# Attention block with feed-forward network and FP4-quantised gating over 16 batches

A Trainium2 kernel in Tile, and a series of changes to it. Each change is traced through the code, then its result is given.

The kernel runs 64 steps, one for each of 16 batches and four head groups, and four trailing steps that finish the last batch. A step computes the attention of one head group in six bursts of `maxima` and `weights`, and between bursts `Work` spends a budget on pieces of other stages: the projections of the next batch, and the output projection and the second feed-forward layer of the previous one. Each step also quantises and multiplies one token tile of the gate network. `InOrder` keeps the instructions of `pe`, and inside the loop those of `dve`, in the order in which the code traces them; readers of some PSUM banks wait in `later` until `caught_up` traces them. Data dependences follow the trace order, and a tile that reuses a slot waits for the accesses of the tile that held it.

## The inputs

The reference program's inputs, by name, type and shape:

~~~text
L0_attn_x: float32 [16, 512, 256]
L0_attn_v_w: float32 [256, 256]
L0_attn_v_b: float32 [256]
L0_attn_out_w: float32 [256, 256]
L0_attn_out_b: float32 [256]
L0_attn_qmod_w: float32 [256, 16]
L0_attn_qmod_b: float32 [16]
L0_attn_kmod_w: float32 [256, 16]
L0_attn_kmod_b: float32 [16]
L0_attn_gate_w: float32 [256, 256]
L0_attn_gate_b: float32 [256]
L0_attn_mod_w: float32 [256, 128]
L0_attn_mod_b: float32 [128]
L0_attn_mod_basis: float32 [8, 16, 16]
L0_attn_freqs: float32 [16, 16, 8, 2]
L0_attn_amps: float32 [16, 16, 8]
L0_attn_phases: float32 [16, 16, 8]
L0_attn_cq_w: float32 [256, 128]
L0_attn_ck_w: float32 [256, 128]
L0_attn_ffn_w1: float32 [256, 1024]
L0_attn_ffn_b1: float32 [1024]
L0_attn_ffn_w2: float32 [1024, 256]
L0_attn_ffn_b2: float32 [256]
L0_attn_ln1_g: float32 [256]
L0_attn_ln1_b: float32 [256]
L0_attn_ln2_g: float32 [256]
L0_attn_ln2_b: float32 [256]
L0_ffn_w_gate: float32 [704, 256]
L0_ffn_w_up: float32 [704, 256]
L0_ffn_w_down: float32 [256, 704]
~~~

## The kernel

This version passes the check below. Parts that the changes do not touch are left out, as marked.

~~~python
import math
from contextlib import ExitStack
import numpy as np
import concourse.bass as bass
import concourse.tile as tile
from concourse import mybir
from concourse.masks import make_identity
from concourse._compat import with_exitstack
F32 = mybir.dt.float32
I32 = mybir.dt.int32
F32R = mybir.dt.float32r
AF = mybir.ActivationFunctionType
ALU = mybir.AluOpType
AX = mybir.AxisListType
PSUM = bass.MemoryType.PSUM
DRAM = bass.MemoryType.DRAM
B, S, D = 16, 512, 256
H, M, W, R = 16, 16, 8, 8
HD = D // H
I_FF = 704
D_FF = 4 * D
ALPHA, MIX, STEP_A = 3.0, 0.15, 6.0
P = 128
NT = S // P
NC = D // P
CR = 8
SLOT = 32
VS = HD + 1
KS = 4 * CR + 4
KM = KS + 2
RV = 640
NEG = -1.0e30
LN_EPS = 1e-5
ROUND = 12582912.0
TURN = 6.283185
LEVEL = 6291456.0
EXPONENT = 0x7F800000
UNDER = 1.0 + 2.0**-22
@with_exitstack
def tile_block(ctx: ExitStack, tc: tile.TileContext, a: dict, pos: bass.AP, win: bass.AP, out: bass.AP):
    nc = tc.nc
    in_order = mybir.DependencyInfo(mybir.DependencyClass.NoSync, mybir.DependencyReason.DATA)
    class InOrder:
        def __init__(self, engine, fixed):
            self.engine, self.fixed, self.last = engine, fixed, None
        def follow(self, i):
            if self.fixed:
                if self.last is not None:
                    tc.add_manual_dep(i.ins, self.last.name, in_order, reason="order of an engine")
                self.last = i.ins
            return i
        def __getattr__(self, name):
            op = getattr(self.engine, name)
            return lambda *args, **kw: self.follow(op(*args, **kw))
    pe, dve = InOrder(nc.tensor, True), InOrder(nc.vector, False)
    def row_to_partitions(pool, src, n, name, eng=None):
        t = pool.tile([P, n], F32, name=name, tag=name)
        (eng or nc.sync).dma_start(out=t, in_=src.partition_broadcast(P))
        return t
    keep = ctx.enter_context(tc.tile_pool(name="keep", bufs=1))
    dram = ctx.enter_context(tc.tile_pool(name="scratch", bufs=1, space=DRAM))
    rstd = [keep.tile([P, NT], F32, name=f"rs{b}", tag=f"rs{b}") for b in range(B)]
    nmr = [keep.tile([P, NT], F32, name=f"nmr{b}", tag=f"nmr{b}") for b in range(B)]
    ident = keep.tile([P, P], F32, name="ident", tag="ident")
    make_identity(nc, ident)
    mhalf = keep.tile([P, NT], F32, name="mhalf", tag="mhalf")
    nc.gpsimd.memset(mhalf, -0.5)
    rv = dram.tile([B, H, RV], F32, name="rv", tag="rv")
    sb = ctx.enter_context(tc.tile_pool(name="sb", bufs=1))
    ps_m = ctx.enter_context(tc.tile_pool(name="ps_m", bufs=1, space=PSUM))
    ps_s = ctx.enter_context(tc.tile_pool(name="ps_s", bufs=1, space=PSUM))
    ps_c = ctx.enter_context(tc.tile_pool(name="ps_c", bufs=1, space=PSUM))
    ps = ctx.enter_context(tc.tile_pool(name="ps", bufs=3, space=PSUM))
    def load_x(b, t=None):
        if t is None:
            t = sb.tile([P, NT, D + 2], F32, name=f"x_{b}", tag="x", bufs=2)
        nc.sync.dma_start(out=t[:, :, :D], in_=a["x"][b].rearrange("(t p) d -> p t d", p=P))
        return t
    def statistics(mv, src):
        st = sb.tile([P, nc.vector.BN_STATS_DIM], F32, name="st", tag="st", bufs=2)
        dve.bn_stats(st, src)
        dve.bn_aggr(mv, st)
    def inverse_deviation(rs, var):
        nc.gpsimd.tensor_scalar(rs, var, LN_EPS, None, ALU.add)
        nc.gpsimd.tensor_tensor(rs, rs, mhalf[:, : rs.shape[1]], ALU.pow)
    def statistics_of(b, x):
        for t in range(NT):
            statistics(x[:, t, D : D + 2], x[:, t, :D])
        inverse_deviation(rstd[b], x[:, :, D + 1])
        nc.gpsimd.tensor_scalar(nmr[b], x[:, :, D], -1.0, None, ALU.mult)
        nc.gpsimd.tensor_tensor(nmr[b], nmr[b], rstd[b], ALU.mult)
    def layernorm(src, mean, rs, gain, bias):
        dve.scalar_tensor_tensor(src, src, mean, gain, ALU.subtract, ALU.mult)
        dve.scalar_tensor_tensor(src, src, rs, bias, ALU.mult, ALU.add)
    x_first = load_x(0)
    FR = 2 * 32 + H
    pos_sb = sb.tile([FR, S], F32, name="pos_sb", tag="ct0")
    fr = sb.tile([FR, M * W], F32, name="fr", tag="xqT")
    fr2 = sb.tile([H, M * W, 2], F32, name="fr2", tag="sl", bufs=2)
# ... lines 100 to 105 left out
    wq = keep.tile([P, NC, P], F32, name="wq", tag="wq")
    wk = keep.tile([P, NC, P], F32, name="wk", tag="wk")
    wm = keep.tile([P, NC, 64], F32, name="wm", tag="wm")
    m_bias = keep.tile([64, 1], F32, name="m_bias", tag="m_bias")
    wv = keep.tile([P, NC, D], F32, name="wv", tag="wv")
    wo = keep.tile([P, NC, D], F32, name="wo", tag="wo")
# ... lines 112 to 119 left out
    NF = D_FF // P
    w1 = keep.tile([P, NC, D_FF], F32, name="w1", tag="w1")
    w2 = keep.tile([P, NF, D], F32, name="w2", tag="w2")
    fb1 = keep.tile([P, NF], F32, name="fb1", tag="fb1")
    sums = keep.tile([P, P], F32R, name="sums", tag="sums")
    rows = keep.tile([P, 3, D], F32R, name="rows", tag="rows")
    NI = (I_FF + P - 1) // P
    i_rows = [min(P, I_FF - i * P) for i in range(NI)]
    wgT = keep.tile([P, NC, I_FF], F32, name="wgT", tag="wgT")
    wuT = keep.tile([P, NC, I_FF], F32, name="wuT", tag="wuT")
    wdT = keep.tile([P, NI, D], F32, name="wdT", tag="wdT")
    v_aug = [keep.tile([P, NT, H, VS], F32, name=f"va{i}", tag=f"va{i}") for i in range(2)]
    def fp4_stages(dst, src, n, width):
        nb = width // 16
        widest = 2 * D if width <= 2 * D else I_FF
        def temporary(name, columns):
            return sb.tile([P, widest // columns], F32, name=f"{name}{widest}", tag=f"{name}{widest}")[
                :n, : width // columns
            ]
        amax, scale, inv = (temporary(x, 16) for x in ("amax", "scale", "inv"))
        def blocks(t):
            return t.rearrange("p (n k) -> p n k", k=16)
        def per_block(t):
            return t.unsqueeze(2).to_broadcast([n, nb, 16])
# ... lines 144 to 149 left out
        m = sb.tile([P, I_FF], F32, name="m", tag="m")[:n, :width]
        dve.tensor_scalar(m.bitcast(I32), dst.bitcast(I32), EXPONENT, None, ALU.bitwise_and)
        dve.tensor_scalar(m, m, 1.0, LEVEL, ALU.max, ALU.mult)
        yield
        dve.tensor_tensor(dst, dst, m, ALU.add)
        yield
        dve.tensor_tensor(dst, dst, m, ALU.subtract)
        nc.gpsimd.tensor_tensor(blocks(dst), blocks(dst), per_block(scale), ALU.mult)
    def fp4(dst, src, n, width):
        for _ in fp4_stages(dst, src, n, width):
            pass
    def bank(name):
        return ps.tile([P, 512], F32, name=name, tag="mm")
    mm = pe.matmul
    def turn(dst, src, one=ident):
        pe.transpose(dst, src, one)
    mask = sb.tile([P, S], F32, name="mask", tag="mask")
# ... lines 167 to 171 left out
    q_d = [dram.tile([H, KS, S], F32, name=f"q_d{i}", tag=f"q_d{i}") for i in range(2)]
    k_d = [dram.tile([H, KM, S], F32, name=f"k_d{i}", tag=f"k_d{i}") for i in range(2)]
    units = sb.tile([2 * H, S], F32, name="units", tag="junk")
# ... lines 175 to 179 left out
    cp = ps_c.tile([P, S], F32, name="cp", tag="cp")
    dve.memset(cp, 0.0)
    xns, vas, gates = {}, {}, {}
    later = []
    def caught_up():
        while later:
            later.pop(0)()
    SHARED = (((0, 0),), ((1, 0), (3, 384)), ((2, 0),))
    def biased(acc, i, lhs, rhs):
        mm(acc, sums, rows[:, i, :], start=True, stop=False)
        for c in range(len(lhs)):
            mm(acc, lhs[c], rhs[c], start=False, stop=(c == len(lhs) - 1))
    def project(b, x):
        xn = sb.tile([P, NT, D], F32, name=f"xn_{b}", tag="xn", bufs=3)
        xns[b] = xn
        for t in range(NT):
            nc.scalar.activation(
                xn[:, t, :], x[:, t, :D], AF.Identity, bias=nmr[b][:, t : t + 1], scale=rstd[b][:, t : t + 1]
            )
        xnT = sb.tile([P, NC, S], F32, name=f"xnT_{b}", tag="xnT")
        for c in range(NC):
# ... lines 201 to 203 left out
            if b == 0:
                nc.scalar.activation(xnT[:, c, :], tp, AF.Copy, accum_out=pooled_first[:, c : c + 1])
            else:
                nc.scalar.copy(xnT[:, c, :], tp)
            yield 0.43
        def halves(name, tag):
            return tuple(
                sb.tile([P, S], F32R, name=f"{name}_{half}_{b}", tag=t, bufs=n)
                for half, t, n in (("hi", "hi", 2), ("lo", tag, 1))
            )
        def split(acc, hi, lo, flip, scale, bias, places):
            step = slice(None, None, -1) if flip else slice(None)
            if bias is None:
                nc.scalar.activation(hi[:, step], acc, AF.Copy, scale=scale)
                op, by = ALU.mult, scale
            else:
                nc.scalar.activation(hi[:, step], acc, AF.Identity, bias=bias)
                op, by = ALU.add, bias
            def rest():
                dve.scalar_tensor_tensor(lo[:, step], acc, by, hi[:, step].bitcast(F32), op, ALU.subtract)
                for half, to in zip((hi, lo), places):
                    for place in to:
                        nc.sync.dma_start(out=place, in_=half.bitcast(F32))
            later.append(rest)
        def projected(w, n):
            acc = bank(f"qk_{b}_{w.name}")
            for c in range(NC):
                mm(acc[:n], w[:, c, :], xnT[:, c, :], start=(c == 0), stop=(c == NC - 1))
            return acc
        qi, ki = q_d[b % 2], k_d[b % 2]
        def content(image, *which):
            return [image[:, CR * i : CR * (i + 1), :] for i in which]
        acc = projected(wq, P)
        split(acc, *halves("q", "hT" if b > 1 else "lo"), True, MIX / math.sqrt(8.0), None, (content(qi, 0, 1), content(qi, 2, 3)))
        yield 1.71
        acc = projected(wk, P)
        split(acc, *halves("k", "lo"), False, 1.0, None, (content(ki, 0, 2), content(ki, 1, 3)))
        yield 1.71
        acc = projected(wm, 64)
        hi, lo = halves("m", "lo")
        for p0, image, at, flip in ((0, qi, own, True), (32, ki, own + 2, False)):
            part = slice(p0, p0 + H)
            split(acc[part], hi[part], lo[part], flip, 1.0, m_bias[part, :], [[image[:, at + i, :]] for i in range(2)])
        yield 1.71
        va = v_aug[b % 2]
        vas[b] = va
        for t in range(NT):
            vp = bank(f"vp_{b}_{t}")
            biased(
                vp[:, :D], 0, [xnT[:, c, t * P : (t + 1) * P] for c in range(NC)], [wv[:, c, :] for c in range(NC)]
            )
            nc.scalar.copy(va[:, t, :, 0:HD], vp[:, :D].rearrange("p (h d) -> p h d", d=HD))
            yield 0.96
    def operands(b, g):
        qs, ks = [], []
        for pair in range(2):
            qT = sb.tile([P, S], F32R, name=f"qT_{b}_{g}_{pair}", tag="qT", bufs=4)
            kT = sb.tile([P, S], F32R, name=f"kT_{b}_{g}_{pair}", tag="kT", bufs=4)
            for i in range(2):
                h = 4 * g + 2 * pair + i
                nc.sync.dma_start(out=qT[64 * i : 64 * i + KS, :].bitcast(F32), in_=q_d[b % 2][h])
                nc.sync.dma_start(out=kT[64 * i : 64 * i + KM, :].bitcast(F32), in_=k_d[b % 2][h])
            qs.append(qT)
            ks.append(kT)
        mx = sb.tile([P, 4, NT], F32, name=f"mx_{b}_{g}", tag="mx", bufs=2)
        return qs, ks, mx
    def maxima(b, g, ops, step, pair):
        qs, ks, mx = ops
        acc = ps_m.tile([P, 2, S], F32, name=f"ms_{b}_{g}_{pair}_{step}", tag="ms")
        for t, at in SHARED[step]:
            n = S - t * P
            for i in range(2):
                p0 = 64 * i
                mm(
                    acc[:, i, at : at + n],
                    qs[pair][p0 : p0 + KS, t * P : (t + 1) * P],
                    ks[pair][p0 : p0 + KS, :n],
                    start=True,
                    stop=True,
                    skip_group_check=True,
                )
        for t, at in SHARED[step]:
            n = S - t * P
            for i in range(2):
                junk = sb.tile([P, S], F32, name=f"junk_{b}_{g}_{pair}_{i}_{t}", tag="junk")
                dve.tensor_tensor_reduce(
                    junk[:, :n], acc[:, i, at : at + n], mask[:, S - n :], 1.0, -3.0e38, ALU.add, ALU.max,
                    mx[:, 2 * pair + i, t : t + 1],
                )
    def subtracted(b, g, ops):
# ... lines 294 to 297 left out
        hi = sb.tile([n, P], F32R, name=f"mhi_{b}_{g}", tag="mhi")
        lo = sb.tile([n, P], F32R, name=f"mlo_{b}_{g}", tag="mlo")
        nc.scalar.activation(hi, mp[:n, :P], AF.Copy, scale=-1.0)
        dve.scalar_tensor_tensor(lo, mp[:n, :P], -1.0, hi.bitcast(F32), ALU.mult, ALU.subtract)
        for pair in range(2):
            for i, half in enumerate((hi, lo)):
                nc.sync.dma_start(
                    out=qs[pair][KS + i :: 64, :].bitcast(F32).rearrange("h (t p) -> h t p", p=P),
                    in_=half[2 * pair * NT : 2 * (pair + 1) * NT, :].bitcast(F32),
                )
    def table_of(b, g):
        table = sb.tile([P, 4, S], F32, name=f"table_{b}_{g}", tag="table", bufs=2)
        line = rv[b, 4 * g, :]
        nc.sync.dma_start(out=table, in_=bass.AP(line.tensor, line.offset, [[1, P], [RV, 4], [1, S]]))
        return table
    def weights(b, g, ops, table, where, step, pair):
        qs, ks, mx = ops
        width = sum(S - j * P for j, at in SHARED[step])
        if pair == 0:
            pr = sb.tile([P, 4, width], F32, name=f"pr_{b}_{g}_{step}", tag=f"pr{step}", bufs=2 if step == 0 else 1)
            for j, at in SHARED[step]:
                where[j] = pr[:, :, at : at + S - j * P]
            where[NT + step] = pr
        pr = where[NT + step]
        acc = ps_s.tile([P, 2, S], F32, name=f"ws_{b}_{g}_{pair}_{step}", tag="ws")
        for j, at in SHARED[step]:
            n = S - j * P
            for i in range(2):
                p0 = 64 * i
                mm(
                    acc[:, i, at : at + n],
                    ks[pair][p0 : p0 + KM, j * P : (j + 1) * P],
                    qs[pair][p0 : p0 + KM, :n],
                    start=True,
                    stop=True,
                    skip_group_check=True,
                )
        nc.scalar.activation(pr[:, 2 * pair : 2 * pair + 2, :], acc[:, :, :width], AF.Exp)
        mine = slice(2 * pair, 2 * pair + 2)
        for j, at in SHARED[step]:
            part = where[j][:, mine, :]
            nc.gpsimd.tensor_tensor(part, part, table[:, mine, j * P :], ALU.mult)
    def context(b, g, where):
        for j in range(NT):
            n = S - j * P
            for i in range(4):
                mm(
                    cp[SLOT * i : SLOT * i + VS, :n],
                    vas[b][:, j, 4 * g + i, :],
                    where[j][:, i, :],
                    start=(j == 0),
                    stop=(j == NT - 1),
                    skip_group_check=True,
                )
        ct = sb.tile([P, S], F32, name=f"ct_{b}_{g}", tag=f"ct{g}")
        nc.scalar.copy(ct[:, ::-1], cp)
        return ct
    def output(b, h, cts, half, mv):
        cTs = {}
        def normal(t):
            tp = bank(f"ctp_{b}_{t}").rearrange("p (h s) -> p h s", s=SLOT)
            for g in range(H // 4):
                turn(tp[:, 4 * g : 4 * g + 4, :].rearrange("p h s -> p (h s)"), cts[g][:, t * P : (t + 1) * P])
            rinv = sb.tile([P, H], F32, name=f"rinv_{b}_{t}", tag="rinv", bufs=2)
            dve.reciprocal(rinv, tp[:, :, HD])
            cx = sb.tile([P, H, HD], F32, name=f"cx_{b}_{t}", tag="cx", bufs=3)
            dve.tensor_tensor(cx, tp[:, :, 0:HD], rinv.unsqueeze(2).to_broadcast([P, H, HD]), ALU.mult)
            return cx.rearrange("p h d -> p (h d)")
        def turned(t, cx):
            t2 = bank(f"ct2_{b}_{t}")
            for c in range(NC):
                turn(t2[:, c * P : (c + 1) * P], cx[:, c * P : (c + 1) * P])
            cTs[t] = sb.tile([P, D], F32, name=f"cT_{b}_{t}", tag="cx", bufs=3)
            nc.scalar.copy(cTs[t], t2[:, :D])
        def product(t):
            op = bank(f"op_{b}_{t}")
            cT = cTs[t]
            biased(op[:, :D], 1, [cT[:, c * P : (c + 1) * P] for c in range(NC)], [wo[:, c, :] for c in range(NC)])
            later.append(lambda: add(t, op))
        def add(t, op):
            dve.tensor_tensor(h[:, t, :], op[:, :D], h[:, t, :], ALU.add)
            statistics(mv[:, t, :], h[:, t, :])
        first, second = 2 * half, 2 * half + 1
        cx = normal(first)
        yield 0.43
        cx2 = normal(second)
        yield 0.43
        turned(first, cx)
        yield 0.21
        turned(second, cx2)
        yield 0.21
        product(first)
        yield 0.96
        product(second)
        yield 0.96
    def normalised(b, h, half, mv):
        rs = sb.tile([P, 2], F32, name=f"rs1_{b}_{half}", tag="rs1")
        inverse_deviation(rs, mv[:, 2 * half : 2 * half + 2, 1])
        for i in range(2):
            t = 2 * half + i
            layernorm(h[:, t, :], mv[:, t, 0:1], rs[:, i : i + 1], g1, b1)
            yield
    def turned_h(b, h, half):
        hT = sb.tile([P, NC, 2 * P], F32, name=f"hT_{b}_{half}", tag="hT")
        tp = bank(f"htp_{b}_{half}")
        for c in range(NC):
            for t in range(2):
                turn(tp[:, (2 * c + t) * P : (2 * c + t + 1) * P], h[:, 2 * half + t, c * P : (c + 1) * P])
        nc.scalar.copy(hT.rearrange("p c t -> p (c t)"), tp)
        return hT
    def expand(b, half, hT):
        acts = []
        for f in range(NF):
            fp = bank(f"f1_{b}_{half}_{f}")
            for c in range(NC):
                mm(fp[:, : 2 * P], w1[:, c, f * P : (f + 1) * P], hT[:, c, :], start=(c == 0), stop=(c == NC - 1))
            act = sb.tile([P, 2 * P], F32, name=f"act_{b}_{half}_{f}", tag="act", bufs=NF + 2)
            nc.scalar.activation(act, fp[:, : 2 * P], AF.Gelu, bias=fb1[:, f : f + 1])
            acts.append(act)
        return acts
    def contract(b, h, half, acts, mv):
        def add(t, f2):
            dve.tensor_tensor(h[:, t, :], f2[:, :D], h[:, t, :], ALU.add)
            statistics(mv[:, t, :], h[:, t, :])
        for t in range(2 * half, 2 * half + 2):
            f2 = bank(f"f2_{b}_{t}")
            at = (t % 2) * P
            mm(f2[:, :D], sums, rows[:, 2, :], start=True, stop=False)
            for f in range(NF):
                mm(f2[:, :D], acts[f][:, at : at + P], w2[:, f, :], start=False, stop=(f == NF - 1))
                if f % 2:
                    yield 0.88
            later.append(lambda t=t, f2=f2: add(t, f2))
    def finish(b, h, half, mv, gated):
        rs = sb.tile([P, 2], F32, name=f"rs2_{b}_{half}", tag="rs2")
        inverse_deviation(rs, mv[:, 2 * half : 2 * half + 2, 1])
        for i in range(2):
            t = 2 * half + i
            layernorm(h[:, t, :], mv[:, t, 0:1], rs[:, i : i + 1], g2, b2)
            xr = sb.tile([P, D], F32, name=f"xr_{b}_{t}", tag="xr", bufs=1)
            nc.sync.dma_start(out=xr, in_=a["x"][b, t * P : (t + 1) * P, :])
            gt = gated[:, t, :]
            nc.gpsimd.tensor_tensor(gt, gt, h[:, t, :], ALU.mult)
            nc.gpsimd.tensor_tensor(gt, gt, xr, ALU.add)
            nc.sync.dma_start(out=out[b, t * P : (t + 1) * P, :], in_=gt)
            yield
    HI = I_FF // 2
    def quantised(b, t, count):
        xq = sb.tile([P, 2, D], F32, name=f"xq_{b}_{t}", tag="xq", bufs=2)
        src = xns[b][:, t : t + count, :].rearrange("p t d -> p (t d)")
        return xq, fp4_stages(xq.rearrange("p t d -> p (t d)")[:, : count * D], src, P, count * D)
    def turned_x(b, t, xq):
        xq = xq[:, t % 2, :]
        tp = bank(f"xqtp_{b}_{t}")
        for c in range(NC):
            turn(tp[:, c * P : (c + 1) * P], xq[:, c * P : (c + 1) * P])
        xqT = sb.tile([P, D], F32, name=f"xqT_{b}_{t}", tag="xqT")
        nc.scalar.copy(xqT, tp[:, :D])
        return xqT
    def hidden(b, t, xqT):
        hid = sb.tile([P, I_FF], F32, name=f"hid_{b}_{t}", tag="hid", bufs=2)
        def halves():
            for s in range(2):
                cut = slice(s * HI, (s + 1) * HI)
                if s == 1:
                    both = ps_s.tile([P, 2, S], F32, name=f"gu_{b}_{t}", tag="ws")
                    gp, up = both[:, 0, :], both[:, 1, :]
                else:
                    gp, up = bank(f"gp_{b}_{t}"), bank(f"up_{b}_{t}")
                for wT, acc in ((wgT, gp), (wuT, up)):
                    for c in range(NC):
                        mm(
                            acc[:, :HI],
                            xqT[:, c * P : (c + 1) * P],
                            wT[:, c, cut],
                            start=(c == 0),
                            stop=(c == NC - 1),
                        )
                sl = sb.tile([P, HI], F32, name=f"sl_{b}_{t}_{s}", tag="sl", bufs=2)
                nc.scalar.activation(sl, gp[:, :HI], AF.Silu)
                dve.tensor_tensor(hid[:, cut], up[:, :HI], sl, ALU.mult)
                yield
        return hid, halves(), fp4_stages(hid, hid, P, I_FF)
    def turned_hidden(b, t, hq):
        hqT = sb.tile([P, NI, P], F32, name=f"hqT_{b}_{t}", tag="hqT")
# ... lines 483 to 493 left out
    def gate(b, t, hqT):
        dp = bank(f"dp_{b}_{t}")
        for i in range(NI):
            n = i_rows[i]
            mm(dp[:, :D], hqT[:n, i, :], wdT[:n, i, :], start=(i == 0), stop=(i == NI - 1))
        nc.scalar.activation(gates[b][:, t, :], dp[:, :D], AF.Silu)
    class Work:
        def __init__(self, pieces):
            self.pieces, self.left = pieces, 0.0
        def spend(self, budget):
            self.left += budget
            while self.left > 0.0:
                cost = next(self.pieces, None)
                if cost is None:
                    break
                self.left -= cost
    def take(pieces, count):
        for _ in range(count):
            yield next(pieces)
    amps_rows = sb.tile([H, M * W], F32, name="amps_rows", tag="mhi")
    nc.scalar.dma_start(out=amps_rows, in_=a["amps"].rearrange("h m w -> h (m w)"))
    def early(n, name):
        return sb.tile([P, D], F32, name=name, tag="act", bufs=NF + 2)[:n]
# ... lines 517 to 519 left out
    mb = sb.tile([P, 1], F32, name="mb", tag="mb")
    basis = sb.tile([P, M], F32, name="basis", tag="basis")
    window = sb.tile([P, S], F32, name="window", tag="hT")
    zeros = sb.tile([P, 2, RV - S], F32, name="zeros", tag="mlo")
# ... lines 524 to 526 left out
    plain = sb.tile([1, 3, D], F32, name="plain", tag="pr1")
    low = sb.tile([1, 3, D], F32R, name="low", tag="hqT")
# ... lines 529 to 538 left out
    pooled_first = sb.tile([P, NC], F32, name="pooled_first", tag="pooled_first")
    x_second = load_x(1)
    def raw_weights(name, parts):
        t = sb.tile([P, I_FF], F32, name=name, tag="hid", bufs=2)
        for to, cut, src in parts:
            nc.sync.dma_start(out=t[to, cut], in_=src)
        return t
    every = slice(0, P)
    def gate_and_up_weights():
        last, half = 5 * P, I_FF - 5 * P
        both = ((a["w_gate"], wgT), (a["w_up"], wuT))
        turning = None
        for i in range(6):
# ... lines 552 to 555 left out
            elif i == 4:
                parts = [(every, slice(k * D, (k + 1) * D), both[k][0][last - P : last, :]) for k in range(2)]
                places = [(both[k][1][:, :, last - P : last], k * P, P) for k in range(2)]
            else:
                parts = [(slice(k * half, (k + 1) * half), slice(0, D), both[k][0][last:, :]) for k in range(2)]
                places = [(both[k][1][:, :, last:], k * half, half) for k in range(2)]
            width = D if i == 5 else 2 * D
            raw = raw_weights(f"raw_{i}", parts)
            fp4(raw[:, :width], raw[:, :width], P, width)
            if turning is not None:
                turn_weights(*turning)
            turning = (i, raw, width, places)
# ... lines 568 to 570 left out
    def turn_weights(i, raw, width, places):
        tp = bank(f"wtp_{i}")
        rows_ = width // NC
        for k in range(width // D):
            for c in range(NC):
                turn(tp[:, c * rows_ + k * P : c * rows_ + (k + 1) * P], raw[:, k * D + c * P : k * D + (c + 1) * P])
        for to, at, n in places:
            nc.scalar.copy(to, tp[:, :width].rearrange("p (c n) -> p c n", c=NC)[:, :, at : at + n])
    gate_and_up = gate_and_up_weights()
    next(gate_and_up)
    beginning = project(0, x_first)
    for _ in take(beginning, 5):
        caught_up()
    ops = operands(0, 0)
    def banded(name, free, pattern, base, width):
        t = sb.tile([P] + free, F32, name=name, tag=name)
        nc.gpsimd.memset(t, 1.0)
        nc.gpsimd.affine_select(
            out=t, in_=t, pattern=pattern, compare_op=ALU.is_ge, fill=0.0, base=base, channel_multiplier=1
        )
        nc.gpsimd.affine_select(
            out=t, in_=t, pattern=[[-k, n] for k, n in pattern], compare_op=ALU.is_ge, fill=0.0,
            base=width - 1 - base, channel_multiplier=-1,
        )
        return t
# ... lines 596 to 607 left out
    own_rows = sb.tile([FR, H], F32, name="own_rows", tag="mdT")
# ... lines 609 to 615 left out
    frs = sb.tile([FR, H, M * W], F32, name="frs", tag="pr0", bufs=2)
# ... lines 617 to 621 left out
    amp = sb.tile([P, H, 2 * M], F32, name="amp", tag="junk")
# ... lines 623 to 632 left out
    def gate_tables(first, n, pT):
# ... lines 634 to 637 left out
        mdT = sb.tile([P, B], F32, name=f"mdT_{first}", tag="mdT")
        dve.tensor_scalar(mdT[:, :n], md[:, :n], mb, None, ALU.add)
        gp = bank(f"gl_{first}")
        for c in range(NC):
# ... lines 642 to 644 left out
        gl = flat.rearrange("b (h m) -> b h m", m=M)
        dve.tensor_tensor(flat, gp[:n, : H * M], gb[:n], ALU.add)
        mx = sb.tile([B, H], F32, name=f"gmx_{first}", tag="gmx")[:n]
        dve.tensor_reduce(mx, gl, AX.X, ALU.max)
        dve.tensor_tensor(gl, gl, mx.unsqueeze(2).to_broadcast([n, H, M]), ALU.subtract)
        nc.scalar.activation(gl, gl, AF.Exp)
        sm = sb.tile([B, H], F32, name=f"gsm_{first}", tag="gsm")[:n]
        dve.tensor_reduce(sm, gl, AX.X, ALU.add)
        dve.reciprocal(sm, sm)
        dve.tensor_tensor(gl, gl, sm.unsqueeze(2).to_broadcast([n, H, M]), ALU.mult)
# ... lines 655 to 660 left out
        dens = sb.tile([P, 2, S], F32, name=f"dens_{first}", tag="table", bufs=2)
# ... lines 662 to 682 left out
    pT_first = sb.tile([P, NC, 1], F32, name="pT_first", tag="pT_first")
    dve.tensor_scalar(pT_first[:, :, 0], pooled_first, 1.0 / S, None, ALU.mult)
    kernels = sb.tile([P, 2, S], F32, name="kernels", tag="gated", bufs=2)
    tables = gate_tables(0, 1, pT_first)
    next(gate_and_up)
    kps = [bank(f"kernels_ps{c}") for c in range(2)]
    rests = {}
    for k in range(H // 2 + 1):
        if k < H // 2:
            pool, tag = ((ps_m, "ms"), (ps_s, "ws"))[k % 2]
            arg = pool.tile([P, 2, S], F32, name=f"arg{k}", tag=tag)
            for e in range(2):
                mm(arg[:, e, :], frs[:, 2 * k + e, :], pos_sb, start=True, stop=True)
            rests[k] = sb.tile([P, 2, S], F32, name=f"rest{k}", tag="table", bufs=2)
            dve.tensor_scalar(rests[k], arg, ROUND, None, ALU.add)
            dve.scalar_tensor_tensor(rests[k], rests[k], -ROUND, arg, ALU.add, ALU.subtract)
        if k in (1, 3, 5):
            next(tables)
        if k in (2, 4, 6, 8):
            next(gate_and_up)
        if k > 0:
            k -= 1
            tag, bufs = (("pr1", 1), ("gated", 2))[k % 2]
            sines = sb.tile([P, 2, S], F32, name=f"sines{k}", tag=tag, bufs=bufs)
# ... lines 707 to 715 left out
    for _ in tables:
        pass
    for i in range(6):
        maxima(0, 0, ops, i // 2, i % 2)
        next(beginning, None)
    subtracted(0, 0, ops)
    xq, stages = quantised(0, 0, 2)
    for _ in stages:
        pass
    def down_weights():
        for c in range(NC):
# ... lines 727 to 746 left out
    b1 = row_to_partitions(keep, a["ln1_b"], D, "b1")
    g2 = row_to_partitions(keep, a["ln2_g"], D, "g2")
    b2 = row_to_partitions(keep, a["ln2_b"], D, "b2")
    nc.sync.dma_start(out=wo, in_=a["out_w"].rearrange("(c p) n -> p c n", p=P))
    pooled = early(B - 1, "pooled")
    seconds, spread = {}, {}
    def read(b):
        statistics_of(b, seconds[b])
        spread[b] = sb.tile([P, NT, B - 1], F32, name=f"spread_{b}", tag="spread", bufs=6)
        nc.gpsimd.memset(spread[b], 0.0)
        nc.gpsimd.tensor_copy(spread[b][:, :, b - 1], rstd[b])
    def pool_of(b):
        acc = bank(f"pooled_{b}")[: B - 1]
        for t in range(NT):
            mm(acc[:, : D + 1], spread[b][:, t, :], seconds[b][:, t, : D + 1], start=(t == 0), stop=(t == NT - 1))
        shift = sb.tile([B, 1], F32, name=f"shift_{b}", tag="shift")[: B - 1]
        nc.scalar.copy(shift, acc[:, D : D + 1])
        if b == 1:
            dve.tensor_scalar(pooled, acc[:, :D], shift, None, ALU.subtract)
        else:
            dve.scalar_tensor_tensor(pooled, acc[:, :D], shift, pooled, ALU.subtract, ALU.add)
    def load_ahead(b):
        place = None
        if b % 4 > 1:
            place = (w1, w2)[b % 2].rearrange("p c n -> p (c n)")[:, : NT * (D + 2)]
            place = place.rearrange("p (t d) -> p t d", t=NT)
        seconds[b] = load_x(b, place)
    def means(first, last):
        for b in range(first, last + 1):
            if b + 2 < B:
                read(b + 2)
            pool_of(b)
            if b + 4 < B:
                load_ahead(b + 4)
            yield 1.8
    def gates_of_rest():
        tp = bank("pooled_tp")
        for c in range(NC):
            turn(tp[:, c * B : c * B + B - 1], pooled[:, c * P : (c + 1) * P], ident[: B - 1, : B - 1])
        pT = sb.tile([P, NC, B - 1], F32, name="pT", tag="pT")
        nc.scalar.activation(
            pT, tp[:, : NC * B].rearrange("p (c b) -> p c b", b=B)[:, :, : B - 1], AF.Copy, scale=1.0 / S
        )
        yield from gate_tables(1, B - 1, pT)
    seconds[1] = x_second
    read(1)
# ... lines 793 to 795 left out
    STEPS = 4 * B
    BURSTS = 6
    waiting, hq, cts, turned_hs, acts, coming, mv = None, None, [], {}, {}, None, None
    xqs = {0: xq}
    stages = iter(())
    dve.fixed = True
    for s in range(STEPS + NT):
        b, g = divmod(s, H // 4)
        old = b - 1
        attends, has_old = s < STEPS, b > 0
        following = divmod(s + 1, H // 4) if s + 1 < STEPS else None
        if waiting is not None:
            cts.append(context(*waiting))
            waiting = None
        def pieces():
            nonlocal coming, mv
            if g == 0:
                if b + 1 < B:
                    coming = project(b + 1, x_second if b == 0 else load_x(b + 1))
                    yield from take(coming, 2)
                if has_old:
                    mv = sb.tile([P, NT, 2], F32, name=f"mv1_{old}", tag="mv1")
                    leaving = output(old, xns[old], cts[:4], 0, mv)
                    yield from take(leaving, 1)
                    if b + 1 < B:
                        yield from take(coming, 1)
                    yield from take(leaving, 2)
                    if b + 1 < B:
                        yield from take(coming, 1)
                    yield from leaving
                    if not attends:
                        yield from output(old, xns[old], cts[:4], 1, mv)
                else:
                    yield from gate_and_up
                    yield from take(coming, 2)
                    yield from down_weights()
            elif g == 1:
                if has_old and attends:
                    leaving = output(old, xns[old], cts[:4], 1, mv)
                    yield from take(leaving, 1)
                    if b + 1 < B:
                        yield from take(coming, 1)
                    yield from take(leaving, 2)
                    if b + 1 < B:
                        yield from take(coming, 1)
                    yield from leaving
                if b + 1 < B:
                    yield from take(coming, 1 if has_old else 3)
                if has_old:
                    turned_hs[0] = turned_h(old, xns[old], 0)
                    yield 0.43
                else:
                    yield from means(1, 5)
            elif has_old:
                if g == 2:
                    mv = sb.tile([P, NT, 2], F32, name=f"mv2_{old}", tag="mv2")
                    if b + 1 < B:
                        yield from coming
                yield from contract(old, xns[old], g - 2, acts[g - 2], mv)
                if g == 2:
                    turned_hs[1] = turned_h(old, xns[old], 1)
                    yield 0.43
            else:
                if g == 2:
                    yield from coming
                yield from means(5 * g - 4, 5 * g)
                if g == 3:
                    yield from gates_of_rest()
        if attends and g == 0:
            gates[b] = sb.tile([P, NT, D], F32, name=f"gated_{b}", tag="gated", bufs=2)
        work = Work(pieces())
        budget = (7.5, 7.3, 9.5, 7.1)[g] / BURSTS
        if attends:
            table, where = table_of(b, g), {}
            if following:
                ahead = operands(*following)
            for i in range(BURSTS):
                if following:
                    maxima(*following, ahead, i // 2, i % 2)
                weights(b, g, ops, table, where, i // 2, i % 2)
                next(stages, None)
                caught_up()
                work.spend(budget)
            waiting = (b, g, where)
        for _ in stages:
            pass
        for _ in work.pieces:
            caught_up()
        caught_up()
        if s == NT - 1:
            for w, name in ((w1, "ffn_w1"), (w2, "ffn_w2")):
                nc.sync.dma_start(out=w, in_=a[name].rearrange("(c p) n -> p c n", p=P))
        if has_old and (g == 1 or not attends):
            cts = cts[4:]
        if attends:
            xqT = turned_x(b, g, xqs[s // 2])
        if hq is not None:
            hqT = turned_hidden(*before, hq)
        if following:
            subtracted(*following, ahead)
        norms = iter(())
        if has_old:
            if g < 2:
                norms = (
                    _ for half in ((g,) if attends else (0, 1) if g == 0 else ()) for _ in normalised(old, xns[old], half, mv)
                )
            else:
                norms = finish(old, xns[old], g - 2, mv, gates[old])
        gating = (before, hqT) if hq is not None else None
        hq = None
        if attends:
            hq, halves, stages = hidden(b, g, xqT)
            before = (b, g)
            ops = ahead
            next(halves)
            next(norms, None)
            next(norms, None)
            next(halves)
        if gating:
            gate(*gating[0], gating[1])
        if has_old and g in (1, 2):
            acts[g - 1] = expand(old, g - 1, turned_hs[g - 1])
        next(stages, None)
        for _ in norms:
            pass
        pair = {1: (b, 2), 2: (b + 1, 0)}.get(g)
        if pair and pair[0] < B:
            xqs[(4 * pair[0] + pair[1]) // 2], more = quantised(*pair, 2)
            next(more)
            stages = (_ for run in (stages, more) for _ in run)
        if g in (1, 2) or not attends:
            for _ in stages:
                pass
_ATTN = [
    "x", "v_w", "v_b", "out_w", "out_b", "qmod_w", "qmod_b", "kmod_w", "kmod_b", "gate_w", "gate_b",
    "mod_w", "mod_b", "mod_basis", "freqs", "amps", "phases", "cq_w", "ck_w", "ffn_w1", "ffn_b1",
    "ffn_w2", "ffn_b2", "ln1_g", "ln1_b", "ln2_g", "ln2_b",
]
_INS = {f"L0_attn_{n}": n for n in _ATTN} | {f"L0_ffn_{n}": n for n in ("w_gate", "w_up", "w_down")}
def _shape_constants():
    d = np.arange(S - 1, -1, -1).astype(np.float32)
    p1 = d / np.float32(S)
    p2 = np.sign(d) * np.sqrt(d + np.float32(1e-6)) / np.float32(math.sqrt(S))
    pos = np.stack([p1, p2, np.ones_like(d)]).astype(np.float32)
    win = np.exp(-(d**2) / np.float32(2.0 * (S / 4.0) ** 2)).astype(np.float32)
    return pos, win
def kernel(**inputs):
    import concourse.bacc as _bacc
    from concourse.bass_utils import run_bass_kernel_spmd as _run
    nc = _bacc.Bacc("TRN2", target_bir_lowering=False, num_devices=1)
    arrays, args = {}, {}
    def add(name, value):
        value = np.ascontiguousarray(value)
        arrays[f"in_{name}_dram"] = value
        return nc.dram_tensor(
            f"in_{name}_dram", value.shape, mybir.dt.from_np(value.dtype), kind="ExternalInput"
        ).ap()
    for name, short in _INS.items():
        args[short] = add(name, inputs[name])
    pos, win = (add(n, v) for n, v in zip(("pos", "win"), _shape_constants()))
    out = nc.dram_tensor("out_0_dram", (B, S, D), F32, kind="ExternalOutput").ap()
    with tile.TileContext(nc) as tc:
# ... lines 958 to 961 left out
~~~

## The check

Each version is built for the chip and then run in the instruction-level simulator with its race detector on. The run must end, and the outputs must be finite and agree with the reference within bounds. A version can fail by a data race (a PSUM bank conflict among them), a semaphore race, a deadlock, NaN or inf, wrong values, a read of memory that it has not written, or a refusal by the build. The simulator fills memory that was never written with NaN and refuses most reads of bytes that still belong to an earlier tile. Tile gives a tile its slot at its first write; tiles of one tag take their slots in the order in which the code first writes them, while other ready work may be reordered; a deadlock over slots is found when the kernel is built.

## Change 1, to the kernel above

~~~diff
--- before.py
+++ after.py
@@ -240,7 +240,7 @@
         split(acc, *halves("k", "lo"), False, 1.0, None, (content(ki, 0, 2), content(ki, 1, 3)))
         yield 1.71
         acc = projected(wm, 64)
-        hi, lo = halves("m", "lo")
+        hi, lo = halves("m", "hT" if b > 1 else "lo")
         for p0, image, at, flip in ((0, qi, own, True), (32, ki, own + 2, False)):
             part = slice(p0, p0 + H)
             split(acc[part], hi[part], lo[part], flip, 1.0, m_bias[part, :], [[image[:, at + i, :]] for i in range(2)])
@@ -425,15 +425,16 @@
             mm(f2[:, :D], sums, rows[:, 2, :], start=True, stop=False)
             for f in range(NF):
                 mm(f2[:, :D], acts[f][:, at : at + P], w2[:, f, :], start=False, stop=(f == NF - 1))
+                if f == NF - 1:
+                    later.append(lambda t=t, f2=f2: add(t, f2))
                 if f % 2:
                     yield 0.88
-            later.append(lambda t=t, f2=f2: add(t, f2))
     def finish(b, h, half, mv, gated):
-        rs = sb.tile([P, 2], F32, name=f"rs2_{b}_{half}", tag="rs2")
-        inverse_deviation(rs, mv[:, 2 * half : 2 * half + 2, 1])
         for i in range(2):
             t = 2 * half + i
-            layernorm(h[:, t, :], mv[:, t, 0:1], rs[:, i : i + 1], g2, b2)
+            rs = sb.tile([P, 1], F32, name=f"rs2_{b}_{t}", tag="rs2", bufs=2)
+            inverse_deviation(rs, mv[:, t, 1:2])
+            layernorm(h[:, t, :], mv[:, t, 0:1], rs, g2, b2)
             xr = sb.tile([P, D], F32, name=f"xr_{b}_{t}", tag="xr", bufs=1)
             nc.sync.dma_start(out=xr, in_=a["x"][b, t * P : (t + 1) * P, :])
             gt = gated[:, t, :]
@@ -807,21 +808,20 @@
         if waiting is not None:
             cts.append(context(*waiting))
             waiting = None
+        down = None
         def pieces():
-            nonlocal coming, mv
+            nonlocal coming, mv, down
             if g == 0:
                 if b + 1 < B:
                     coming = project(b + 1, x_second if b == 0 else load_x(b + 1))
-                    yield from take(coming, 2)
+                    if not has_old:
+                        yield from take(coming, 2)
                 if has_old:
                     mv = sb.tile([P, NT, 2], F32, name=f"mv1_{old}", tag="mv1")
                     leaving = output(old, xns[old], cts[:4], 0, mv)
-                    yield from take(leaving, 1)
+                    yield from take(leaving, 4)
                     if b + 1 < B:
-                        yield from take(coming, 1)
-                    yield from take(leaving, 2)
-                    if b + 1 < B:
-                        yield from take(coming, 1)
+                        yield from take(coming, 2)
                     yield from leaving
                     if not attends:
                         yield from output(old, xns[old], cts[:4], 1, mv)
@@ -851,7 +851,8 @@
                     mv = sb.tile([P, NT, 2], F32, name=f"mv2_{old}", tag="mv2")
                     if b + 1 < B:
                         yield from coming
-                yield from contract(old, xns[old], g - 2, acts[g - 2], mv)
+                down = contract(old, xns[old], g - 2, acts[g - 2], mv)
+                yield from take(down, NF // 2) if g == 3 and attends else down
                 if g == 2:
                     turned_hs[1] = turned_h(old, xns[old], 1)
                     yield 0.43
@@ -864,7 +865,7 @@
         if attends and g == 0:
             gates[b] = sb.tile([P, NT, D], F32, name=f"gated_{b}", tag="gated", bufs=2)
         work = Work(pieces())
-        budget = (7.5, 7.3, 9.5, 7.1)[g] / BURSTS
+        budget = (4.1 if has_old else 7.5, 6.4, 10.0, 3.6 if has_old else 7.1)[g] / BURSTS
         if attends:
             table, where = table_of(b, g), {}
             if following:
@@ -873,12 +874,9 @@
                 if following:
                     maxima(*following, ahead, i // 2, i % 2)
                 weights(b, g, ops, table, where, i // 2, i % 2)
-                next(stages, None)
                 caught_up()
                 work.spend(budget)
             waiting = (b, g, where)
-        for _ in stages:
-            pass
         for _ in work.pieces:
             caught_up()
         caught_up()
@@ -908,24 +906,36 @@
             before = (b, g)
             ops = ahead
             next(halves)
-            next(norms, None)
-            next(norms, None)
+            if g != 3:
+                next(norms, None)
+                next(norms, None)
             next(halves)
+            next(stages)
+            if has_old and g == 0 and b + 1 < B:
+                for _ in take(coming, 2):
+                    caught_up()
+                caught_up()
+            if has_old and g == 3:
+                next(norms)
+                for _ in down:
+                    pass
+                caught_up()
         if gating:
             gate(*gating[0], gating[1])
         if has_old and g in (1, 2):
             acts[g - 1] = expand(old, g - 1, turned_hs[g - 1])
-        next(stages, None)
-        for _ in norms:
-            pass
+        if not attends:
+            for _ in norms:
+                pass
         pair = {1: (b, 2), 2: (b + 1, 0)}.get(g)
         if pair and pair[0] < B:
             xqs[(4 * pair[0] + pair[1]) // 2], more = quantised(*pair, 2)
             next(more)
             stages = (_ for run in (stages, more) for _ in run)
-        if g in (1, 2) or not attends:
-            for _ in stages:
-                pass
+        for _ in stages:
+            pass
+        for _ in norms:
+            pass
 _ATTN = [
     "x", "v_w", "v_b", "out_w", "out_b", "qmod_w", "qmod_b", "kmod_w", "kmod_b", "gate_w", "gate_b",
     "mod_w", "mod_b", "mod_basis", "freqs", "amps", "phases", "cq_w", "ck_w", "ffn_w1", "ffn_b1",
~~~

The change spreads `project`, `contract` and `finish` work differently over each step, quantises `hid` wholly within its step, and places the `m` low half under tag `hT` for later batches. Two things are to be checked: whether `add` has written `mv` and `h` for a tile before `finish` reads them at `g == 3`, and whether the `hT` slot changes owners without a cycle between `pe` and `dve`.

`NF` is 8 and `contract` yields after every odd `f`, so `take(down, NF // 2)` stops at the fourth yield of tile 2. `later.append(lambda t=t, f2=f2: add(t, f2))` stands before that yield, and `caught_up()` after the pieces traces it: `h[:, 2, :]` and `mv[:, 2, :]` are written. Then `next(norms)` reads tile 2 alone. `for _ in down:` runs tile 3, `caught_up()` traces its `add`, and the final loop over `norms` reads tile 3. Each read follows its write.

Tag `hT` has one slot. For projected batches above 1 its owners are the `q` low half at `g == 0`, the `m` low half at `g == 1`, `turned_h` half 0 later in those pieces, and half 1 at `g == 2`. The `m` piece costs 1.71 against 6.4 / 6 = 1.07, so `spend` stops and `caught_up` traces its two `rest` calls before another piece. Low halves are read by DMAs traced with them, `turned_h` tiles by 16 matmuls of `expand` ending the same step. Every last reader precedes the next first write, so no circle closes.

Verdict: it passes the check.

Result: the version passed the check.

## Change 2, on top of change 1

~~~diff
--- before.py
+++ after.py
@@ -240,7 +240,7 @@
         split(acc, *halves("k", "lo"), False, 1.0, None, (content(ki, 0, 2), content(ki, 1, 3)))
         yield 1.71
         acc = projected(wm, 64)
-        hi, lo = halves("m", "hT" if b > 1 else "lo")
+        hi, lo = halves("m", "lo")
         for p0, image, at, flip in ((0, qi, own, True), (32, ki, own + 2, False)):
             part = slice(p0, p0 + H)
             split(acc[part], hi[part], lo[part], flip, 1.0, m_bias[part, :], [[image[:, at + i, :]] for i in range(2)])
~~~

The change gives the low half of the `wm` projection the tag `lo` for every batch, where it took `hT` for batches above 1. Two things are to be checked: whether the DMAs that read the `k` low half can free the single `lo` slot before `dve` must write the `m` low half, and whether the remaining owners of `hT` still follow one another in code order.

The `wk` piece runs in `for _ in take(coming, 2):` after the halves at `g == 0`, and `caught_up()` in that loop traces its `rest`: one `dve` write of the low half and two DMAs that read it into `content(ki, 1, 3)`. The `wm` piece is the fifth of `project` and is taken at `g == 1`, a step later. The two DMAs need the `k` low half and a `k_d` image whose readers were traced with the batch before; nothing later on `dve` holds them back. The `m` write waits for their completion and then has the slot. Both `wm` calls of `split` write one tile, so the slot changes hands once. For `b` 0 and 1 the replaced expression also gave `lo`.

Tag `hT` is left with the `q` low half at `g == 0`, `turned_h` half 0 at `g == 1` and half 1 at `g == 2`. Two DMAs traced with its write read the first; `expand` reads each other tile at the end of its own step. The owners follow one another in code order.

Verdict: it passes the check.

Result: the version passed the check.

## Change 3, on top of change 1

~~~diff
--- before.py
+++ after.py
@@ -924,18 +924,17 @@
             gate(*gating[0], gating[1])
         if has_old and g in (1, 2):
             acts[g - 1] = expand(old, g - 1, turned_hs[g - 1])
-        if not attends:
-            for _ in norms:
-                pass
+        next(stages, None)
+        for _ in norms:
+            pass
         pair = {1: (b, 2), 2: (b + 1, 0)}.get(g)
         if pair and pair[0] < B:
             xqs[(4 * pair[0] + pair[1]) // 2], more = quantised(*pair, 2)
             next(more)
             stages = (_ for run in (stages, more) for _ in run)
-        for _ in stages:
-            pass
-        for _ in norms:
-            pass
+        if g in (1, 2) or not attends:
+            for _ in stages:
+                pass
 _ATTN = [
     "x", "v_w", "v_b", "out_w", "out_b", "qmod_w", "qmod_b", "kmod_w", "kmod_b", "gate_w", "gate_b",
     "mod_w", "mod_b", "mod_basis", "freqs", "amps", "phases", "cq_w", "ck_w", "ffn_w1", "ffn_b1",
~~~

The change advances `stages` once more after `expand`, runs `norms` before `quantised`, and drains `stages` at the end of a step only for `g` 1 and 2 or without attention. Two things are to be checked: whether every stage on `hid` has been traced before `turned_hidden` reads `hq`, and whether the single slot of tag `m` is released before another `fp4_stages` writes it.

`hidden` returns a fresh `fp4_stages(hid, hid, P, I_FF)` as `stages`. At `g` 0 and 3 it is advanced by `next(stages)` after the halves and by `next(stages, None)` after `expand`; `if g in (1, 2) or not attends:` then skips the drain, and the bursts do not touch it. Two yields are printed in `fp4_stages`, so two calls stop no later than the second. `dve.tensor_tensor(dst, dst, m, ALU.subtract)` and the multiplication by `per_block(scale)` stand behind it. In the next step `turned_hidden(*before, hq)` reads `hid` without them, and `hq, halves, stages = hidden(b, g, xqT)` drops the generator. After the last attention step the drain comes, but behind that read.

A dropped generator leaves no untraced reader that `m` would wait for; at `g` 1 and 2 `(stages, more)` finishes `hid` before `more` goes on. The slot is not the fault.

The unscaled `hid` reaches `gates` through `gate`, and `finish` multiplies it into `out`: tiles 0 and 3 of each batch are wrong.

Verdict: it gives wrong values.

Result: the version gave wrong values.

~~~text
output 0 (16, 512, 256): relative error 1.137e+00 (under 2e-2 is asked for); farthest at (2, 30, 184): -115.8440933227539 for -36.469276428222656
~~~

## Change 4, on top of change 2

~~~diff
--- before.py
+++ after.py
@@ -814,14 +814,10 @@
             if g == 0:
                 if b + 1 < B:
                     coming = project(b + 1, x_second if b == 0 else load_x(b + 1))
-                    if not has_old:
-                        yield from take(coming, 2)
+                    yield from take(coming, 2)
                 if has_old:
                     mv = sb.tile([P, NT, 2], F32, name=f"mv1_{old}", tag="mv1")
                     leaving = output(old, xns[old], cts[:4], 0, mv)
-                    yield from take(leaving, 4)
-                    if b + 1 < B:
-                        yield from take(coming, 2)
                     yield from leaving
                     if not attends:
                         yield from output(old, xns[old], cts[:4], 1, mv)
~~~

The change takes the first two pieces of `coming` ahead of `output` at `g == 0` in every batch, and then runs `leaving` without interruption. Two things are to be checked: whether the later `take(coming, 2)` after `halves` still yields the `wq` and `wk` projections, and whether the three `mm` banks and three `cx` slots can be freed in the new order of `pe` and `dve`.

`project` yields twice in its loop over `c`, then once each after `wq`, `wk` and `wm`. The two pieces now taken first are the two of that loop. With an old batch no other line of the `g == 0` pieces takes from `coming`, so `for _ in take(coming, 2):` after the halves gets the third and fourth, `wq` and `wk`, each followed by `caught_up()`. Batch 0 passed `if not has_old:` and so takes the same two at the same spot.

Each `c` piece reads its `tp` by a scalar copy within the piece; `normal` and `turned` also read their banks at once. Only `product` leaves its reader in `later`. It costs 0.96 against 4.1 / 6 = 0.68, so `spend` stops after it and `caught_up` traces `add` before another bank is taken. One of three banks waits. Tag `cx` gets four tiles over three slots: two from `normal`, two from `turned`. The fourth takes the first's slot, whose readers are the transposes of `turned(first, cx)`, one piece earlier on `pe`. No wait points forward.

Verdict: it passes the check.

Result: the version passed the check.

## Change 5, on top of change 1

~~~diff
--- before.py
+++ after.py
@@ -865,7 +865,7 @@
         if attends and g == 0:
             gates[b] = sb.tile([P, NT, D], F32, name=f"gated_{b}", tag="gated", bufs=2)
         work = Work(pieces())
-        budget = (4.1 if has_old else 7.5, 6.4, 10.0, 3.6 if has_old else 7.1)[g] / BURSTS
+        budget = (7.5, 7.3, 9.5, 7.1)[g] / BURSTS
         if attends:
             table, where = table_of(b, g), {}
             if following:
@@ -874,6 +874,7 @@
                 if following:
                     maxima(*following, ahead, i // 2, i % 2)
                 weights(b, g, ops, table, where, i // 2, i % 2)
+                next(stages, None)
                 caught_up()
                 work.spend(budget)
             waiting = (b, g, where)
~~~

The change restores the earlier four budgets for `work` and calls `next(stages, None)` in every burst. Two things are to be checked: whether the readers queued in `later` are traced early enough for the three `mm` banks to be reused under the altered budgets, and whether `stages` stands at a point where the extra calls keep the quantisation of `hid` and `xq` complete and in order.

While pieces remain, `left` is at most 0 when a burst calls `spend`, and the largest budget is 9.5 / 6 = 1.58. Pieces that queue a reader cost 1.71 in `project`, 0.96 in `product` and 0.88 in `contract`. A 1.71 piece ends the call. After a `product` or the end of a `contract` tile, the next piece is another `product`, the next tile, a `vp` projection or `turned_h`. The first three cost at least 0.88, and two such costs exceed 1.58; `turned_h` is the last piece of its step. So at most one further bank is taken before `caught_up` traces the queued reader, and the third of the three `mm` banks stays free.

`stages` starts as `iter(())`. Each attention step fills it in `hidden`, chains `more` behind it at `g` 1 and 2, and ends with an unconditional `for _ in stages:`. The bursts of the next step therefore meet an exhausted generator: all six calls return `None` and trace nothing. `hid` and `xq` are complete, in order, a step or more before `turned_hidden` and `turned_x` read them.

Verdict: it passes the check.

Result: the version passed the check.

## Change 6, on top of change 2

~~~diff
--- before.py
+++ after.py
@@ -425,10 +425,9 @@
             mm(f2[:, :D], sums, rows[:, 2, :], start=True, stop=False)
             for f in range(NF):
                 mm(f2[:, :D], acts[f][:, at : at + P], w2[:, f, :], start=False, stop=(f == NF - 1))
-                if f == NF - 1:
-                    later.append(lambda t=t, f2=f2: add(t, f2))
                 if f % 2:
                     yield 0.88
+            later.append(lambda t=t, f2=f2: add(t, f2))
     def finish(b, h, half, mv, gated):
         for i in range(2):
             t = 2 * half + i
@@ -814,14 +813,10 @@
             if g == 0:
                 if b + 1 < B:
                     coming = project(b + 1, x_second if b == 0 else load_x(b + 1))
-                    if not has_old:
-                        yield from take(coming, 2)
+                    yield from take(coming, 2)
                 if has_old:
                     mv = sb.tile([P, NT, 2], F32, name=f"mv1_{old}", tag="mv1")
                     leaving = output(old, xns[old], cts[:4], 0, mv)
-                    yield from take(leaving, 4)
-                    if b + 1 < B:
-                        yield from take(coming, 2)
                     yield from leaving
                     if not attends:
                         yield from output(old, xns[old], cts[:4], 1, mv)
~~~

The change queues the `add` of `contract` after the loop over `f` instead of before its last yield, and takes two pieces of `coming` ahead of `output` at `g == 0`. Two things are to be checked: whether `add` for the first tile is traced before `next(norms)` reads its `mv` at `g == 3`, and whether the `mm` banks turn over in the new `g == 0` order.

`NF` is 8, and `contract` yields at `f` 1, 3, 5 and 7. `later.append(lambda t=t, f2=f2: add(t, f2))` now stands behind the loop, after the fourth yield. At `g == 3`, `take(down, NF // 2)` makes four calls and stops at that yield, so the `add` of tile 2 is not in `later` and the `caught_up()` calls after the pieces trace nothing for it. After the halves `next(norms)` runs `finish` for tile 2, and `inverse_deviation(rs, mv[:, t, 1:2])` reads `mv[:, 2, 1:2]`. Only then does `for _ in down:` resume and queue that `add`. The `mv` tile was made at `g == 2`, where just entries 0 and 1 were written. Step 7 is the first such step, with old batch 0: the read is traced before its write and meets unwritten memory. The layernorm of `h[:, 2, :]` likewise precedes its sum.

The `g == 0` order is sound: each `product` costs 0.96 against 4.1 / 6 = 0.68, so `caught_up` traces its reader before another of the three banks is taken.

Verdict: it reads memory that it has not written, or goes out of bounds.

Result: the version read memory that it had not written, or went out of bounds.

~~~text
RuntimeError: Attempt to read data for sbuf tensor mv2_0_2718 (id: 586) accessed memory that's uninitialized
~~~

## Change 7, on top of change 2

~~~diff
--- before.py
+++ after.py
@@ -814,14 +814,10 @@
             if g == 0:
                 if b + 1 < B:
                     coming = project(b + 1, x_second if b == 0 else load_x(b + 1))
-                    if not has_old:
-                        yield from take(coming, 2)
+                    yield from take(coming, 2)
                 if has_old:
                     mv = sb.tile([P, NT, 2], F32, name=f"mv1_{old}", tag="mv1")
                     leaving = output(old, xns[old], cts[:4], 0, mv)
-                    yield from take(leaving, 4)
-                    if b + 1 < B:
-                        yield from take(coming, 2)
                     yield from leaving
                     if not attends:
                         yield from output(old, xns[old], cts[:4], 1, mv)
@@ -877,6 +873,8 @@
                 caught_up()
                 work.spend(budget)
             waiting = (b, g, where)
+        for _ in stages:
+            pass
         for _ in work.pieces:
             caught_up()
         caught_up()
~~~

The change takes two pieces of `coming` ahead of an unbroken `output` at `g == 0`, and adds a drain of `stages` after the bursts. Two things are to be checked: whether the `mm`, `cx` and `xnT` slots can be freed in the new order of `pe` and `dve`, and whether the drain leaves the quantisation of `hid` and `xq` complete and free of a cycle over `m`.

At `g == 0` the first two pieces of `coming` write `xnT` by scalar copies that read `tp` within the piece. `xnT` has one slot; its previous owner was last read by the `vp` matmuls that `yield from coming` traced at `g == 2` of the batch before. `normal` and `turned` read their `mm` banks at once. `product` queues its reader but costs 0.96 against 4.1 / 6 = 0.68, so `spend` stops and `caught_up` traces `add` before another bank is taken. Tag `cx` gets four tiles over three slots; the fourth takes the first's, read by the transposes of `turned(first, cx)` one piece earlier. The `take(coming, 2)` after the halves still gets `wq` and `wk`, pieces three and four. All waits point backward.

Each attention step ends with an unconditional `for _ in stages:`, which finishes `hid` and any chained `more`; before the first step `stages` is `iter(())`. The added drain precedes `hidden`, so it finds an exhausted generator. It traces no write of `m`, and `turned_hidden` and `turned_x` read values finished in an earlier step or in setup.

Verdict: it passes the check.

Result: the version passed the check.
